# A change to a kernel

A Trainium2 kernel in raw Bass. Each change is traced through the code before it is run; then its result is given, and at the end why.

## The inputs

From the reference program:

~~~python
kernel_name = 'mk_decoder_postln_d2_seqx_r4_91c077'
~~~

The reference program's inputs, by name, type and shape:

~~~text
x: float32 [8, 256, 512]
ctx_2048: float32 [8, 256, 512]
mask_BxSxS2_ff0: float32 [8, 256, 256]
L0_attn_Wq: float32 [512, 2048]
L0_attn_Wk: float32 [512, 1024]
L0_attn_Wv: float32 [512, 1024]
L0_attn_Wg: float32 [512, 8]
L0_attn_Wc: float32 [2048, 512]
L0_attn_bc: float32 [512]
L0_ffn_w_router: float32 [512, 128]
L0_ffn_w_gate: float32 [512, 2048]
L0_ffn_w_up: float32 [512, 2048]
L0_ffn_w_down: float32 [256, 512]
L0_ffn_amplitudes: float32 [128, 8, 2]
L0_ffn_expert_scale: float32 [128]
L0_ffn_shared_w_gate: float32 [512, 512]
L0_ffn_shared_w_up: float32 [512, 512]
L0_ffn_shared_w_down: float32 [512, 512]
L1_attn_Wq: float32 [512, 512]
L1_attn_Wk: float32 [128, 512]
L1_attn_Wv: float32 [128, 512]
L1_attn_memory: float32 [128, 128]
L1_attn_memory_norm: float32 [128, 1]
L1_attn_memory_weight: float32 [1]
L1_xattn_wq: float32 [512, 512]
L1_xattn_bq: float32 [512]
L1_xattn_wk: float32 [512, 512]
L1_xattn_bk: float32 [512]
L1_xattn_wv: float32 [512, 512]
L1_xattn_bv: float32 [512]
L1_xattn_wo: float32 [512, 512]
L1_xattn_bo: float32 [512]
L1_ffn_router_w: float32 [8, 512]
L1_ffn_down_w: float32 [8, 16, 512]
L1_ffn_up_w: float32 [8, 512, 16]
~~~

## The kernel

This version passes the check below. Parts that the changes do not touch are left out, as marked.

~~~python
from contextlib import ExitStack
import numpy as np
import concourse.bass as bass
from concourse import mybir
F32 = mybir.dt.float32
F32R = mybir.dt.float32r
BF16 = mybir.dt.bfloat16
I32 = mybir.dt.int32
ALU = mybir.AluOpType
ACTF = mybir.ActivationFunctionType
AX = mybir.AxisListType
NT = 16
NP = 4
KC = 4
MAGIC = 12582912.0
NEG = -1.0e30
class Queue:
    def __init__(self, sem):
        self.sem, self.n, self.ops, self.seen, self.last = sem, 0, [], {}, None
    def wait(self, *tokens):
        for t in tokens:
            if t is None:
                continue
            sem, value = t
            if self.seen.get(sem.name, 0) < value:
                self.seen[sem.name] = value
                self.ops.append(["wait", (sem, value), {}, None])
    def put(self, name, *a, **k):
        self.ops.append([name, a, k, None])
        self.last = self.ops[-1]
    def mark(self):
        if self.last is None:
            return None
        if self.last[3] is None:
            self.n += 1
            self.last[3] = (self.sem, 1, self.n)
        return (self.sem, self.last[3][2])
    def step(self):
        t = self.mark()
        self.wait(t)
        return t
    def replay(self, calls, eng):
        for name, a, k, inc in self.ops:
            if name == "wait":
                eng.wait_ge(a[0], a[1])
                continue
            i = calls[name](*a, **k)
            if inc is not None:
                i.then_inc(inc[0], inc[1])
class Banks:
    def __init__(self, pe):
        self.pe, self.busy, self.free, self.age, self.clock = pe, [False] * 8, [()] * 8, list(range(-8, 0)), 0
    def take(self, n=1):
        starts = [b for b in range(0, 8, n) if not any(self.busy[b:b + n])]
        b = min(starts, key=lambda s: max(self.age[s:s + n]))
        for i in range(b, b + n):
            self.busy[i] = True
            self.pe.wait(*self.free[i])
        return b
    def give(self, b, n, *tokens):
        self.clock += 1
        for i in range(b, b + n):
            self.busy[i], self.free[i], self.age[i] = False, tokens, self.clock
def decoder(nc, d, out):
    ctx = ExitStack()
    with ctx:
        sems = [0]
        def sem(name):
            return ctx.enter_context(nc.semaphore(name))
        PE, ACT, DVE, POOL, SP = (Queue(sem(n)) for n in ("s_pe", "s_act", "s_dve", "s_pool", "s_sp"))
        QS = (PE, ACT, DVE, POOL)
        PS = ctx.enter_context(nc.psum_tensor("PS", [128, 8, 512], F32))
        banks = Banks(PE)
        def load(dst, src, after=()):
            SP.wait(*after)
            sems[0] += 1
            s = sem(f"s_d{sems[0]}")
            SP.put("dma", dst, src)
            SP.last[3] = (s, 16, 16)
            return (s, 16)
        def tensor(stack, name, shape, dt=F32):
            return stack.enter_context(nc.sbuf_tensor(name, shape, dt))
        def fence():
            marks = [q.mark() for q in QS]
            for q in (*QS, SP):
                q.wait(*[m for m in marks if m is not None and not (q is not SP and m[0].name == q.sem.name)])
            return marks
        xN = tensor(ctx, "xN", [128, NT, 512])
        XH = tensor(ctx, "XH", [128, KC, 2048], F32R)
        XL = tensor(ctx, "XL", [128, KC, 2048], F32R)
        idF = tensor(ctx, "idF", [128, 128])
        onesF = tensor(ctx, "onesF", [128, 128])
        idB = tensor(ctx, "idB", [128, 128], BF16)
        st = tensor(ctx, "st", [128, 4, 6])
# ... lines 95 to 99 left out
        tx = [None] * NT
        POOL.put("memset", idF[:, :], 0.0)
        POOL.put("memset", onesF[:, :], 1.0)
        POOL.step()
# ... lines 104 to 107 left out
        t_const = POOL.mark()
        def split(dh, dl, src, *after, lo=None):
            ACT.wait(*after)
            ACT.put("activation", dh, src, ACTF.Copy)
            th = ACT.mark()
            q = lo or DVE
            q.wait(th, *after)
            q.put("tensor_tensor", dl, src, dh.bitcast(F32), ALU.subtract)
            return th, q.mark()
        def mm3(o, s, m, first, last, pick_s, pick_m):
            sh, sl = s
            mh, ml = m
            for i, (a, b) in enumerate(((sh, mh), (sh, ml), (sl, mh))):
                PE.put("matmul", o, pick_s(a), pick_m(b), start=first and i == 0, stop=last and i == 2)
        def norm(tiles, *after):
            DVE.wait(*after)
            n = len(tiles)
            for i, t in enumerate(tiles):
                DVE.wait(tx[t])
                DVE.put("bn_stats", st[:, i, :], xN[:, t, :])
            DVE.step()
            for i, t in enumerate(tiles):
                DVE.put("bn_aggr", mv[:, i, :], st[:, i, :])
            DVE.step()
            DVE.put("tensor_scalar", nv[:, 0:n], mv[:, 0:n, 1], 1e-5, None, ALU.add)
            DVE.step()
            DVE.put("tensor_scalar", ny[:, 0:n].bitcast(I32), nv[:, 0:n].bitcast(I32), -0.5, float(0x5f3759df),
                    ALU.mult, ALU.add)
            DVE.step()
            for _ in range(4):
                DVE.put("tensor_tensor", na[:, 0:n], ny[:, 0:n], ny[:, 0:n], ALU.mult)
                DVE.step()
                DVE.put("scalar_tensor_tensor", out=nb[:, 0:n], in0=na[:, 0:n], scalar=-0.5, in1=nv[:, 0:n],
                        op0=ALU.mult, op1=ALU.mult)
                DVE.step()
                DVE.put("scalar_tensor_tensor", out=ny[:, 0:n], in0=nb[:, 0:n], scalar=1.5, in1=ny[:, 0:n],
                        op0=ALU.add, op1=ALU.mult)
                DVE.step()
            for i, t in enumerate(tiles):
                DVE.put("tensor_scalar", xN[:, t, :], xN[:, t, :], mv[:, i, 0:1], ny[:, i:i + 1],
                        ALU.subtract, ALU.mult)
                tx[t] = DVE.mark()
        def add_to_x(t, src, *after):
            DVE.wait(tx[t], *after)
            DVE.put("tensor_tensor", xN[:, t, :], src, xN[:, t, :], ALU.add)
            tx[t] = DVE.mark()
            return tx[t]
        def turn(tiles, kc):
            b = banks.take()
            PE.wait(t_const)
            for i, t in enumerate(tiles):
                PE.wait(tx[t])
                PE.put("transpose", PS[:, b, i * 128:(i + 1) * 128], xN[:, t, kc * 128:(kc + 1) * 128], idF[:, :])
            return b, PE.mark()
        def turn_split(p, tX):
            toks = []
            for kc in range(KC):
                b, t = turn(range(4 * p, 4 * p + 4), kc)
                c = slice(512 * p, 512 * p + 512)
                th, tl = split(XH[:, kc, c], XL[:, kc, c], PS[:, b, :], t)
                banks.give(b, 1, tl)
                toks += [th, tl]
            tX[p] = toks
        def attention(units, mode, sc, Pb, Tb, nmb, mxb, evac):
            causal = mode == "causal"
            W = 384 if causal else 512
# ... lines 174 to 179 left out
            group = [None]
            def scores(u, i):
                b = banks.take(2)
                PE.wait(*u["after"])
# ... lines 184 to 186 left out
                src = PS[:, b:b + 2, :]
                DVE.wait(t, free_p[i % len(Pb)])
                if u.get("mask") is not None:
                    u["mask"](b, mx)
# ... lines 191 to 197 left out
                tn = DVE.mark()
                ACT.wait(tn, free_p[i % len(Pb)])
                for r, a, c0, w in rows:
                    ACT.put("activation", pb[:, a, c0:c0 + w], src[:, a, c0:c0 + w], ACTF.Exp,
# ... lines 202 to 205 left out
            def turns(i, te):
# ... lines 207 to 214 left out
                q = evac(i)
                q.wait(tt, free_t[i % len(Tb)])
                if q is ACT:
                    q.put("activation", tb[:, :, 0:W], PS[:, b:b + 2, 0:W], ACTF.Copy)
# ... lines 219 to 222 left out
                return tc
            def values(u, i, tc):
                tb = Tb[i % len(Tb)]
                if u["first"]:
                    group[0] = banks.take()
                b = group[0]
                PE.wait(tc)
                for a, q, o, blocks in u["values"]:
                    for n, (c, v) in enumerate(blocks):
                        PE.put("matmul", PS[:, b, o:o + v.shape[1]], tb[:, a, c:c + 128], v,
                               start=n == 0, stop=n == len(blocks) - 1)
                tp = PE.mark()
                free_t[i % len(Tb)] = tp
                if u["last"] is not None:
                    banks.give(b, 1, u["last"](b, tp))
# ... lines 238 to 246 left out
        with ExitStack() as ph:
            W = lambda name, shape, dt=F32: tensor(ph, name, shape, dt)
            gQK, gV, gC = W("gQK", [128, KC, 384]), W("gV", [128, KC, 256]), W("gC", [128, 2, 512])
            QKH, QKL = W("QKH", [128, KC, 384], F32R), W("QKL", [128, KC, 384], F32R)
            VH, VL = W("VH", [128, KC, 256], F32R), W("VL", [128, KC, 256], F32R)
            CH, CL = W("CH", [128, 2, 512], F32R), W("CL", [128, 2, 512], F32R)
            V = W("V", [128, NT, 2, 130])
            qk = W("qk", [128, 3, 512])
            A = W("A", [128, 2, 3, 128])
            E = W("E", [128, 2, 384])
# ... lines 257 to 262 left out
            MSK, UT, DM = W("MSK", [128, 128]), W("UT", [128, 256]), W("DM", [128, 2, 128])
# ... lines 264 to 322 left out
            def weights_qk(t, *after):
                ACT.wait(*after)
                POOL.wait(*after)
                t_w["qk"] = split(QKH[:, :, :], QKL[:, :, :], gQK[:, :, :], t, lo=POOL)
            def weights_v(t, *after):
                ACT.wait(*after)
                POOL.wait(*after)
                t_w["v"] = split(VH[:, :, :], VL[:, :, :], gV[:, :, :], t, lo=POOL)
            def weights_c(t, *after):
                ACT.wait(*after)
                POOL.wait(*after)
                t_w["c"] = split(CH[:, :, :], CL[:, :, :], gC[:, :, :], t, lo=POOL)
# ... lines 335 to 337 left out
            S = {"qkb": None, "B": None, "E": None, "C": [None, None], "D": None, "Er": None, "yN": [None, None],
# ... lines 339 to 341 left out
            SC = 128.0 ** -0.5
# ... lines 343 to 489 left out
            N = len(steps)
# ... lines 491 to 516 left out
        with ExitStack() as ph:
            W = lambda name, shape, dt=F32: tensor(ph, name, shape, dt)
            cT = [W(f"cT{i}", [128, KC, 512]) for i in range(2)]
            cN = W("cN", [128, 4, 512])
            qT = [W(f"qT{i}", [128, KC, 512]) for i in range(2)]
            Vc = [W(f"Vc{i}", [128, 4, 16, 33]) for i in range(2)]
            Pb = [W(f"Pb{i}", [128, 2, 384]) for i in range(3)]
            Tb = [W(f"Tb{i}", [128, 2, 384]) for i in range(3)]
            mxb = [W(f"mxb{i}", [128, 4]) for i in range(3)]
            nmb = [W(f"nmb{i}", [128, 4]) for i in range(3)]
            oN = [W(f"oN{i}", [128, 2, 16, 32]) for i in range(2)]
            rc = W("rc", [128, 8, 1])
            NG = W("NG", [128, 128], BF16)
            NGf = W("NGf", [128, 128])
            POOL.put("memset", NGf[:, :], 0.0)
            for i in range(2):
                POOL.put("memset", Vc[i][:, :, :, 32:33], 1.0)
            POOL.step()
            POOL.put("affine_select", out=NGf[:, :], in_=NGf[:, :], compare_op=ALU.is_ge, fill=NEG, base=0,
                     pattern=[[-1, 128]], channel_multiplier=1)
            POOL.step()
            POOL.put("tensor_copy", NG[:, :], NGf[:, :])
            t_ng = POOL.mark()
            t_used = [None, None]
            t_o = [None, None]
            SC2 = 32.0 ** -0.5
            for p in range(NP):
                z = p % 2
                tc_ = load(cT[z][:, :, :], d["cT"][:, :, 512 * p:512 * p + 512], after=(t_used[z],))
                tn_ = load(cN[:, :, :], d["c"][:, 4 * p:4 * p + 4, :], after=(POOL.mark(),))
                POOL.wait(tn_, t_used[z])
                POOL.put("tensor_copy", Vc[z][:, :, :, 0:32], cN[:, :, :].rearrange("p t (h c) -> p t h c", h=16))
                tv = POOL.mark()
                tqs = []
                for kc in range(KC):
                    b, t = turn(range(4 * p, 4 * p + 4), kc)
                    q = (ACT, DVE)[kc % 2]
                    q.wait(t, t_used[z])
                    if q is ACT:
                        q.put("activation", qT[z][:, kc, :], PS[:, b, :], ACTF.Copy)
                    else:
                        q.put("tensor_copy", qT[z][:, kc, :], PS[:, b, :])
                    tqs.append(q.mark())
                    banks.give(b, 1, tqs[-1])
                units = []
                for j in (0, 1):
                    for hp in range(8):
                        def sc_(b, j=j, hp=hp, z=z):
                            for a in (0, 1):
                                h = 2 * hp + a
                                kc, r = h // 4, 32 * (h % 4)
                                q0 = 256 * j
                                qs, ks = qT[z][r:r + 32, kc, :], cT[z][r:r + 32, kc, :]
                                PE.put("matmul", PS[:, b + a, 0:128], qs[:, q0:q0 + 128], ks[:, q0:q0 + 128],
                                       start=True, stop=False, skip_group_check=True)
                                PE.put("matmul", PS[:, b + a, 0:128], idB[:, :], NG[:, :],
                                       start=False, stop=True, skip_group_check=True)
                                PE.put("matmul", PS[:, b + a, 128:256], qs[:, q0 + 128:q0 + 256], ks[:, q0:q0 + 128],
                                       start=True, stop=True, skip_group_check=True)
                                PE.put("matmul", PS[:, b + a, 256:384], qs[:, q0 + 128:q0 + 256], ks[:, q0 + 128:q0 + 256],
                                       start=True, stop=False, skip_group_check=True)
                                PE.put("matmul", PS[:, b + a, 256:384], idB[:, :], NG[:, :],
                                       start=False, stop=True, skip_group_check=True)
                        vals = []
                        for a in (0, 1):
                            h = 2 * hp + a
                            hh = h % 4
                            v0, v1 = Vc[z][:, 2 * j, h, :], Vc[z][:, 2 * j + 1, h, :]
                            vals.append((a, 0, hh * 33, [(0, v0)]))
                            vals.append((a, 1, (4 + hh) * 33, [(128, v0), (256, v1)]))
                        def last(b, tp, j=j, hp=hp, p=p):
                            v = PS[:, b, 0:264].rearrange("p (s c) -> p s c", s=8)
                            DVE.wait(tp, t_o[j])
                            DVE.put("reciprocal", rc[:, :, :], v[:, :, 32:33])
                            DVE.step()
                            h0 = 4 * (hp // 2)
                            for q in (0, 1):
                                DVE.put("tensor_tensor", oN[j][:, q, h0:h0 + 4, :], v[:, 4 * q:4 * q + 4, 0:32],
                                        rc[:, 4 * q:4 * q + 4, :].broadcast_to([128, 4, 32]), ALU.mult)
                            t = DVE.mark()
                            if hp == 7:
                                DVE.step()
                                for q in (0, 1):
                                    add_to_x(4 * p + 2 * j + q, oN[j][:, q, :, :].rearrange("p h c -> p (h c)"))
                                norm([4 * p + 2 * j, 4 * p + 2 * j + 1])
                            return t
                        units.append(dict(after=[tc_, tv, t_ng, *tqs], scores=sc_, values=vals, first=hp % 2 == 0,
                                          last=last if hp % 2 else None))
                attention(units, "causal", SC2, Pb, Tb, nmb, mxb, lambda i: (ACT, DVE)[i % 2])
                t_used[z] = PE.mark()
            fence()
        with ExitStack() as ph:
            W = lambda name, shape, dt=F32: tensor(ph, name, shape, dt)
            sg = [W(f"sg{i}", [128, KC, 512]) for i in range(2)]
            WH = [W(f"WH{i}", [128, KC, 512], F32R) for i in range(2)]
            WL = [W(f"WL{i}", [128, KC, 512], F32R) for i in range(2)]
# ... lines 613 to 616 left out
            DH, DL = W("DH", [128, 6, 512], F32R), W("DL", [128, 6, 512], F32R)
# ... lines 618 to 638 left out
            for p in range(NP):
                turn_split(p, tX)
            with ExitStack() as rt:
# ... lines 642 to 648 left out
                for p in range(NP):
                    b = banks.take()
                    PE.wait(*tr, *tX[p])
                    for i in range(4):
                        for kc in range(KC):
# ... lines 654 to 714 left out
            def fetch(k):
                name, i = names[k]
                src = d[name] if i is None else d[name][i]
                tl_[k] = load(sg[k % 2][:, :, :], src, after=tw[k - 2] if k >= 2 else tr)
            def split_w(k):
                ACT.wait(tdone[k - 2] if k >= 2 else t_router)
                POOL.wait(tdone[k - 2] if k >= 2 else t_router)
                tw[k] = split(WH[k % 2][:, :, :], WL[k % 2][:, :, :], sg[k % 2][:, :, :], tl_[k], lo=POOL)
# ... lines 723 to 768 left out
            def down(t, toks):
                nonlocal tT
                b = banks.take()
                PE.wait(*toks, *td_)
                for c in range(6):
                    mm3(PS[:, b, :], (tH, tL), (DH, DL), c == 0, c == 5, lambda a: a[:, c, :], lambda a: a[:, c, :])
                tT = PE.mark()
                banks.give(b, 1, add_to_x(t, PS[:, b, :], tT))
                if t % 4 == 3:
                    norm(range(t - 3, t + 1))
# ... lines 779 to 820 left out
        with ExitStack() as ph:
            W = lambda name, shape, dt=F32: tensor(ph, name, shape, dt)
            wst = W("wst", [128, KC, 768])
            WH, WL = W("aWH", [128, KC, 768], F32R), W("aWL", [128, KC, 768], F32R)
# ... lines 825 to 860 left out
            for p in range(NP):
                turn_split(p, tX)
            tu = None
            for p in range(NP):
                c = slice(512 * p, 512 * p + 512)
                tq = []
                for m in range(6):
                    b = banks.take()
                    PE.wait(*tw, *tX[p])
                    for kc in range(KC):
                        mm3(PS[:, b, :], (WH, WL), (XH, XL), kc == 0, kc == KC - 1,
# ... lines 872 to 899 left out
                    else:
# ... lines 901 to 906 left out
                        for i in range(4):
                            PE.put("transpose", PS[:, b, 128 * i:128 * i + 128], vT[:, 128 * i:128 * i + 128], idF[:, :])
                        ACT.wait(PE.mark(), t_on, tu)
                        ACT.put("activation", Vc[:, :, :, 0:16], PS[:, b, :].rearrange("p (t h c) -> p t h c", t=4, h=8),
                                ACTF.Copy)
# ... lines 912 to 935 left out
                for j in (0, 1):
                    for m in range(4):
                        for r in range(4):
                            def sc_(b, j=j, m=m, r=r):
                                rows = slice(32 * r, 32 * r + 32)
                                for q in (0, 1):
                                    PE.put("matmul", PS[:, b + q, :], qT[rows, m, 256 * j + 128 * q:256 * j + 128 * q + 128],
                                           kEO[rows, j, :, :].rearrange("p e k -> p (e k)"), start=True, stop=True)
                            vals = []
                            for q in (0, 1):
                                for e in (0, 1):
                                    h = 2 * r + e
                                    vals.append((q, q, (8 * q + h) * 17,
                                                 [(256 * e + 128 * k, Vc[:, 2 * j + k, h, :]) for k in (0, 1)]))
                            def last(b, tp, j=j, m=m, p=p):
                                v = PS[:, b, 0:272].rearrange("p (s c) -> p s c", s=16)
                                DVE.wait(tp, DVE.mark())
                                DVE.put("reciprocal", rc[:, :, :], v[:, :, 16:17])
                                DVE.step()
                                DVE.put("tensor_scalar", rc2[:, :, :], rc[:, :, :], w0[:, 0:1], None, ALU.mult)
                                DVE.step()
                                for q in (0, 1):
                                    DVE.put("tensor_tensor", oN[2 * (j % 2) + q][:, m, :, :], v[:, 8 * q:8 * q + 8, 0:16],
                                            rc2[:, 8 * q:8 * q + 8, :].broadcast_to([128, 8, 16]), ALU.mult)
                                t = DVE.mark()
                                if m == 3:
                                    DVE.step()
                                    for q in (0, 1):
                                        add_to_x(4 * p + 2 * j + q,
                                                 oN[2 * (j % 2) + q][:, :, :, :].rearrange("p m h c -> p (m h c)"))
                                    norm([4 * p + 2 * j, 4 * p + 2 * j + 1])
                                return t
# ... lines 968 to 972 left out
        with ExitStack() as ph:
            W = lambda name, shape, dt=F32: tensor(ph, name, shape, dt)
            wst = [W(f"xst{i}", [128, KC, 512]) for i in range(2)]
            WKH, WKL = W("WKH", [128, KC, 512], F32R), W("WKL", [128, KC, 512], F32R)
            WVH, WVL = W("WVH", [128, KC, 512], F32R), W("WVL", [128, KC, 512], F32R)
            qw, ow = W("qw", [128, KC, 512], BF16), W("ow", [128, KC, 512], BF16)
            qtmp, qb = W("qtmp", [128, 512]), W("qb", [128, 512], BF16)
            sw, so = W("sw", [128, 4]), W("so", [128, 4])
            soB, boB, bvB = W("soB", [128, 512]), W("boB", [128, 512]), W("bvB", [128, 512])
# ... lines 982 to 1009 left out
            INV = float(np.float32(1.0 / np.sqrt(32)))
            DVE.put("tensor_scalar", bqs[:, :], bq[:, :], INV, None, ALU.mult)
            t_bqs = DVE.mark()
            tqb = [None]
            def quantise(src, s_out, *after):
                DVE.wait(*after)
                DVE.put("tensor_reduce", s_out, src, AX.X, ALU.max, apply_absolute_value=True)
# ... lines 1017 to 1069 left out
            for p in range(NP):
# ... lines 1071 to 1121 left out
                for j in (0, 1):
                    t_m = load(mk[j][:, :, :], d["mask"][:, 4 * p + 2 * j:4 * p + 2 * j + 2, :], after=(tmk[j],))
                    units = []
                    for hp in range(8):
                        def sc_(b, j=j, hp=hp):
                            for a in (0, 1):
                                h = 2 * hp + a
                                rows = slice(32 * (h % 4), 32 * (h % 4) + 32)
                                for q in (0, 1):
                                    PE.put("matmul", PS[:, b + a, 256 * q:256 * q + 256],
                                           qT[rows, h // 4, 256 * j + 128 * q:256 * j + 128 * q + 128],
                                           kT[rows, h // 4, 256 * j:256 * j + 256], start=True, stop=True,
                                           skip_group_check=True)
                        def mask(b, mx, j=j, t_m=t_m):
                            DVE.wait(t_m)
                            v = PS[:, b:b + 2, :]
                            for a in (0, 1):
                                for q in (0, 1):
                                    s = v[:, a, 256 * q:256 * q + 256]
                                    DVE.put("tensor_tensor_reduce", out=s, in0=s, in1=mk[j][:, q, :], scale=1.0,
                                            scalar=-3.0e38, op0=ALU.add, op1=ALU.max,
                                            accum_out=mx[:, 2 * a + q:2 * a + q + 1])
                        vals = []
                        for a in (0, 1):
                            for q in (0, 1):
                                h = 2 * hp + a
                                vals.append((a, q, (4 * q + h % 4) * 33,
                                             [(256 * q + 128 * k, Vc[:, 2 * j + k, h, :]) for k in (0, 1)]))
                        def last(b, tp, j=j, hp=hp):
                            v = PS[:, b, 0:264].rearrange("p (s c) -> p s c", s=8)
                            DVE.wait(tp, DVE.mark())
                            DVE.put("reciprocal", rc[:, :, :], v[:, :, 32:33])
                            DVE.step()
                            h0 = 4 * (hp // 2)
                            for q in (0, 1):
                                DVE.put("tensor_tensor", oN[:, q, 32 * h0:32 * h0 + 128].rearrange("p (h c) -> p h c", h=4),
                                        v[:, 4 * q:4 * q + 4, 0:32], rc[:, 4 * q:4 * q + 4, :].broadcast_to([128, 4, 32]),
                                        ALU.mult)
                            return DVE.mark()
# ... lines 1161 to 1185 left out
        with ExitStack() as ph:
            W = lambda name, shape, dt=F32: tensor(ph, name, shape, dt)
            wst, ust = W("fst", [128, KC, 136]), W("ust", [128, 512])
            WH, WL = W("fWH", [128, KC, 136], F32R), W("fWL", [128, KC, 136], F32R)
            UH, UL = W("UH", [128, 512], F32R), W("UL", [128, 512], F32R)
# ... lines 1191 to 1211 left out
            for p in range(NP):
                turn_split(p, tX)
                c = slice(512 * p, 512 * p + 512)
                b = banks.take()
                PE.wait(*tw, *tX[p])
                for i in range(4):
                    for kc in range(KC):
# ... lines 1219 to 1278 left out
                norm(range(4 * p, 4 * p + 4))
                SP.wait(DVE.mark())
                sems[0] += 1
                s = sem(f"s_o{p}")
# ... lines 1283 to 1287 left out
                gates[("o", p)] = (s, 16)
            SP.wait(*[gates[("o", p)] for p in range(NP)])
        block = ctx.enter_context(nc.Block())
        @block.tensor
        def _(e):
            PE.replay({"matmul": e.matmul, "transpose": e.transpose}, e)
        @block.scalar
        def _(e):
            ACT.replay({"activation": e.activation}, e)
        @block.vector
        def _(e):
            DVE.replay({"tensor_tensor": e.tensor_tensor, "tensor_scalar": e.tensor_scalar, "tensor_copy": e.tensor_copy,
                        "scalar_tensor_tensor": e.scalar_tensor_tensor, "tensor_reduce": e.tensor_reduce,
                        "reciprocal": e.reciprocal, "memset": e.memset, "max": e.max, "match_replace": e.match_replace,
                        "bn_stats": e.bn_stats, "bn_aggr": e.bn_aggr,
                        "tensor_tensor_reduce": e.tensor_tensor_reduce}, e)
        @block.gpsimd
        def _(e):
            POOL.replay({"tensor_tensor": e.tensor_tensor, "tensor_scalar": e.tensor_scalar,
                         "tensor_copy": e.tensor_copy, "memset": e.memset, "affine_select": e.affine_select}, e)
        @block.sync
        def _(e):
            SP.replay({"dma": e.dma_start}, e)
def kernel(**inputs):
# ... lines 1312 to 1319 left out
    lay = {
        "x": tiles(x), "xT": tiles(x.T), "c": tiles(c), "cT": tiles(c.T),
        "mask": tiles(a["mask_BxSxS2_ff0"].reshape(2048, 256)),
# ... lines 1323 to 1344 left out
    for name, v in lay.items():
        v = _np.ascontiguousarray(v)
        arrays[f"in_{name}"] = v
        d[name] = nc.dram_tensor(f"in_{name}", v.shape, _mybir.dt.from_np(v.dtype), kind="ExternalInput").ap()
    out = nc.dram_tensor("out_0", (128, 16, 512), _mybir.dt.float32, kind="ExternalOutput").ap()
# ... lines 1350 to 1353 left out
~~~

## The check

Each version is built for the chip and then run in the instruction-level simulator with its race detector on. The run must end, and the outputs must be finite and agree with the reference within bounds. A version can fail by a data race, a semaphore race, a deadlock, NaN or inf, wrong values, a read of memory that it has not written, or a refusal by the build. The simulator fills memory that was never written with NaN and refuses most reads of bytes that still belong to an earlier tile.

## Change 1, to the kernel above

~~~diff
--- before.py
+++ after.py
@@ -86,11 +86,13 @@
                 q.wait(*[m for m in marks if m is not None and not (q is not SP and m[0].name == q.sem.name)])
             return marks
         xN = tensor(ctx, "xN", [128, NT, 512])
-        XH = tensor(ctx, "XH", [128, KC, 2048], F32R)
-        XL = tensor(ctx, "XL", [128, KC, 2048], F32R)
+        soB = tensor(ctx, "soB", [128, 512])
+        sw = tensor(ctx, "sw", [128, 4])
+        so = tensor(ctx, "so", [128, 4])
         idF = tensor(ctx, "idF", [128, 128])
         onesF = tensor(ctx, "onesF", [128, 128])
         idB = tensor(ctx, "idB", [128, 128], BF16)
+        onesel = tensor(ctx, "onesel", [128, 4, 32])
         st = tensor(ctx, "st", [128, 4, 6])
         mv = tensor(ctx, "mv", [128, 4, 2])
         nv = tensor(ctx, "nv", [128, 4])
@@ -100,11 +102,14 @@
         tx = [None] * NT
         POOL.put("memset", idF[:, :], 0.0)
         POOL.put("memset", onesF[:, :], 1.0)
+        POOL.put("memset", onesel[:, :, :], 0.0)
         POOL.step()
         POOL.put("affine_select", out=idF[:, :], in_=idF[:, :], compare_op=ALU.not_equal, fill=1.0,
                  base=0, pattern=[[-1, 128]], channel_multiplier=1)
         POOL.step()
         POOL.put("tensor_copy", idB[:, :], idF[:, :])
+        for i in range(4):
+            POOL.put("memset", onesel[:, i, i:i + 1], 1.0)
         t_const = POOL.mark()
         def split(dh, dl, src, *after, lo=None):
             ACT.wait(*after)
@@ -159,7 +164,7 @@
                 PE.wait(tx[t])
                 PE.put("transpose", PS[:, b, i * 128:(i + 1) * 128], xN[:, t, kc * 128:(kc + 1) * 128], idF[:, :])
             return b, PE.mark()
-        def turn_split(p, tX):
+        def turn_split(p, tX, XH, XL):
             toks = []
             for kc in range(KC):
                 b, t = turn(range(4 * p, 4 * p + 4), kc)
@@ -168,6 +173,104 @@
                 banks.give(b, 1, tl)
                 toks += [th, tl]
             tX[p] = toks
+        def drive(J, prep, s1, rows, st, pv, pv_at, fins):
+            acts = {}
+            def at(slot, order, f, *a):
+                acts.setdefault(slot, []).append((order, len(acts), f, a))
+            for j in range(J):
+                base = 8 * j
+                for i, f in enumerate(prep(j)):
+                    at(base - 15 + min(i, 6), 5 + i, f)
+                for u, o in enumerate((0, 1, 2, 2, 3, 4, 5, 5)):
+                    at(base - 8 + o, 0, s1, j, u)
+                at(base - 2, 0, rows, j)
+                for u in range(8):
+                    at(base + u, 1, st, j, u)
+                for g, u in enumerate(pv_at):
+                    at(base + u + 2, 2, pv, j, g)
+                for lag, f in fins:
+                    at(base + 7 + lag, 4, f, j)
+            for slot in sorted(acts):
+                for _, _, f, a in sorted(acts[slot], key=lambda x: (x[0], x[1])):
+                    f(*a)
+        keyed, row_room = {}, []
+        def sends(key, pairs, *after):
+            SP.wait(*after)
+            if key not in keyed:
+                keyed[key] = [sem("s_k%d" % len(keyed)), 0]
+            k = keyed[key]
+            for dst, src in pairs:
+                SP.put("dma", dst, src)
+                k[1] += 16
+                SP.last[3] = (k[0], 16, k[1])
+            return (k[0], k[1])
+        def add_pool(t, cols, src, *after):
+            POOL.wait(tx[t], *after)
+            POOL.put("tensor_tensor", xN[:, t, cols], src, xN[:, t, cols], ALU.add)
+            tx[t] = POOL.mark()
+            return tx[t]
+        def turn_batch(j, XH, XL, *after):
+            toks = []
+            for c in (0, 2):
+                b = banks.take()
+                PE.wait(t_const, tx[2 * j], tx[2 * j + 1])
+                for k in (0, 1):
+                    for i in (0, 1):
+                        PE.put("transpose", PS[:, b, 256 * k + 128 * i:256 * k + 128 * i + 128],
+                               xN[:, 2 * j + i, (c + k) * 128:(c + k) * 128 + 128], idF[:, :])
+                t = PE.mark()
+                DVE.wait(*after)
+                th, tl = split(XH[:, c:c + 2, :], XL[:, c:c + 2, :], PS[:, b, :].rearrange("p (a n) -> p a n", a=2),
+                               t, *after)
+                banks.give(b, 1, tl)
+                toks += [th, tl]
+            return toks
+        def stack_q(key, z, QH, QL, *after):
+            return sends(key, [(z[32 * r:32 * r + 32, :, :].rearrange("r (m i) t -> r i m t", i=4)[:, i, :, :].bitcast(F32),
+                                s[32 * i:32 * i + 32, :, :].bitcast(F32))
+                               for r, s in enumerate((QH, QH, QL)) for i in range(4)], *after)
+        def maxima(key, M, mh, ml, z, t, *after):
+            b = banks.take()
+            PE.wait(t, t_const)
+            for q in (0, 1):
+                PE.put("transpose", PS[0:16, b, 128 * q:128 * q + 128], M[:, q, :], idF[:, :])
+            t = PE.mark()
+            ACT.wait(t, *after)
+            ACT.put("activation", mh[:, :], PS[0:16, b, 0:256], ACTF.Copy, scale=-1.0)
+            th = ACT.mark()
+            DVE.wait(th, *after)
+            DVE.put("scalar_tensor_tensor", out=ml[:, :], in0=PS[0:16, b, 0:256], scalar=-1.0, in1=mh[:, :].bitcast(F32),
+                    op0=ALU.mult, op1=ALU.subtract)
+            tl = DVE.mark()
+            banks.give(b, 1, tl)
+            r = nc.dram_tensor("rows%d" % len(row_room), (2, 16, 256), F32, kind="Internal").ap()
+            row_room.append(r)
+            t1 = sends((key, "w"), [(r[i], s[:, :].bitcast(F32)) for i, s in enumerate((mh, ml))], th, tl)
+            return t, sends((key, "r"), [(z[96:98, :, :].bitcast(F32), r)], t1, *after)
+        def finish32(bd, nT, dT, rc, oN, *after):
+            ACT.wait(PE.mark(), *after)
+            ACT.put("activation", dT[:, :], PS[:, bd, 0:256], ACTF.Copy)
+            t = ACT.mark()
+            banks.give(bd, 1, t)
+            b = banks.take(2)
+            b1 = banks.take()
+            PE.wait(t, *after)
+            for q in (0, 1):
+                PE.put("transpose", PS[:, b1, 128 * q:128 * q + 128], dT[:, 128 * q:128 * q + 128], idF[:, :])
+            for q in (0, 1):
+                for g in range(4):
+                    PE.put("transpose", PS[:, b + q, 128 * g:128 * g + 128], nT[:, g, 128 * q:128 * q + 128], idF[:, :])
+            tp = PE.mark()
+            DVE.wait(tp, *after)
+            DVE.put("reciprocal", rc[:, :, :, 0].rearrange("p q (g i) -> p q i g", g=4),
+                    PS[:, b1, 0:256].rearrange("p (q i r) -> p q i r", q=2, i=4)[:, :, :, 0:4])
+            t = DVE.step()
+            banks.give(b1, 1, t)
+            for q in (0, 1):
+                DVE.put("tensor_tensor", oN[:, q, :, :], PS[:, b + q, :].rearrange("p (h c) -> p h c", h=16),
+                        rc[:, q, :, :].broadcast_to([128, 16, 32]), ALU.mult)
+            banks.give(b, 2, DVE.mark())
+            return tp
         def attention(units, mode, sc, Pb, Tb, nmb, mxb, evac):
             causal = mode == "causal"
             W = 384 if causal else 512
@@ -246,6 +349,7 @@
                     values(units[i - 2], i - 2, tc[i - 2])
         with ExitStack() as ph:
             W = lambda name, shape, dt=F32: tensor(ph, name, shape, dt)
+            XH, XL = W("aXH", [128, KC, 2048], F32R), W("aXL", [128, KC, 2048], F32R)
             gQK, gV, gC = W("gQK", [128, KC, 384]), W("gV", [128, KC, 256]), W("gC", [128, 2, 512])
             QKH, QKL = W("QKH", [128, KC, 384], F32R), W("QKL", [128, KC, 384], F32R)
             VH, VL = W("VH", [128, KC, 256], F32R), W("VL", [128, KC, 256], F32R)
@@ -516,97 +620,132 @@
             fence()
         with ExitStack() as ph:
             W = lambda name, shape, dt=F32: tensor(ph, name, shape, dt)
-            cT = [W(f"cT{i}", [128, KC, 512]) for i in range(2)]
-            cN = W("cN", [128, 4, 512])
-            qT = [W(f"qT{i}", [128, KC, 512]) for i in range(2)]
-            Vc = [W(f"Vc{i}", [128, 4, 16, 33]) for i in range(2)]
-            Pb = [W(f"Pb{i}", [128, 2, 384]) for i in range(3)]
-            Tb = [W(f"Tb{i}", [128, 2, 384]) for i in range(3)]
-            mxb = [W(f"mxb{i}", [128, 4]) for i in range(3)]
-            nmb = [W(f"nmb{i}", [128, 4]) for i in range(3)]
-            oN = [W(f"oN{i}", [128, 2, 16, 32]) for i in range(2)]
-            rc = W("rc", [128, 8, 1])
-            NG = W("NG", [128, 128], BF16)
-            NGf = W("NGf", [128, 128])
+            QH, QL = W("cQH", [128, KC, 256], F32R), W("cQL", [128, KC, 256], F32R)
+            qs = [W(f"cqs{i}", [98, 16, 256], F32R) for i in range(3)]
+            ks = [W(f"cks{i}", [98, 16, 256], F32R) for i in range(3)]
+            kr = [W(f"ckr{i}", [96, 8, 256]) for i in range(2)]
+            V = [W(f"cV{i}", [128, 2, 512]) for i in range(3)]
+            PT = [W(f"cPT{i}", [128, 2, 384]) for i in range(6)]
+            nT, dT = W("cnT", [128, 4, 256]), W("cdT", [128, 256])
+            M = [W(f"cM{i}", [128, 2, 16]) for i in range(2)]
+            mh, ml = W("cmh", [16, 256], F32R), W("cml", [16, 256], F32R)
+            oN = W("coN", [128, 2, 16, 32])
+            rc = W("crc", [128, 2, 16, 1])
+            NGf = W("NGf", [128, 256])
+            NG, NGT = W("NG", [128, 128], BF16), W("NGT", [128, 256], BF16)
             POOL.put("memset", NGf[:, :], 0.0)
-            for i in range(2):
-                POOL.put("memset", Vc[i][:, :, :, 32:33], 1.0)
+            for z in range(3):
+                DVE.put("memset", ks[z][96:98, :, :].bitcast(F32), 1.0)
+            t_on = DVE.mark()
+            POOL.step()
+            POOL.put("affine_select", out=NGf[:, 0:128], in_=NGf[:, 0:128], compare_op=ALU.is_ge, fill=NEG, base=0,
+                     pattern=[[-1, 128]], channel_multiplier=1)
+            POOL.step()
+            POOL.put("tensor_copy", NG[:, :], NGf[:, 0:128])
+            POOL.step()
+            POOL.put("memset", NGf[:, :], 0.0)
             POOL.step()
             POOL.put("affine_select", out=NGf[:, :], in_=NGf[:, :], compare_op=ALU.is_ge, fill=NEG, base=0,
-                     pattern=[[-1, 128]], channel_multiplier=1)
+                     pattern=[[0, 2], [1, 128]], channel_multiplier=-1)
             POOL.step()
-            POOL.put("tensor_copy", NG[:, :], NGf[:, :])
+            POOL.put("tensor_copy", NGT[:, :], NGf[:, :])
             t_ng = POOL.mark()
-            t_used = [None, None]
-            t_o = [None, None]
             SC2 = 32.0 ** -0.5
-            for p in range(NP):
-                z = p % 2
-                tc_ = load(cT[z][:, :, :], d["cT"][:, :, 512 * p:512 * p + 512], after=(t_used[z],))
-                tn_ = load(cN[:, :, :], d["c"][:, 4 * p:4 * p + 4, :], after=(POOL.mark(),))
-                POOL.wait(tn_, t_used[z])
-                POOL.put("tensor_copy", Vc[z][:, :, :, 0:32], cN[:, :, :].rearrange("p t (h c) -> p t h c", h=16))
-                tv = POOL.mark()
-                tqs = []
-                for kc in range(KC):
-                    b, t = turn(range(4 * p, 4 * p + 4), kc)
-                    q = (ACT, DVE)[kc % 2]
-                    q.wait(t, t_used[z])
-                    if q is ACT:
-                        q.put("activation", qT[z][:, kc, :], PS[:, b, :], ACTF.Copy)
-                    else:
-                        q.put("tensor_copy", qT[z][:, kc, :], PS[:, b, :])
-                    tqs.append(q.mark())
-                    banks.give(b, 1, tqs[-1])
-                units = []
-                for j in (0, 1):
-                    for hp in range(8):
-                        def sc_(b, j=j, hp=hp, z=z):
-                            for a in (0, 1):
-                                h = 2 * hp + a
-                                kc, r = h // 4, 32 * (h % 4)
-                                q0 = 256 * j
-                                qs, ks = qT[z][r:r + 32, kc, :], cT[z][r:r + 32, kc, :]
-                                PE.put("matmul", PS[:, b + a, 0:128], qs[:, q0:q0 + 128], ks[:, q0:q0 + 128],
-                                       start=True, stop=False, skip_group_check=True)
-                                PE.put("matmul", PS[:, b + a, 0:128], idB[:, :], NG[:, :],
-                                       start=False, stop=True, skip_group_check=True)
-                                PE.put("matmul", PS[:, b + a, 128:256], qs[:, q0 + 128:q0 + 256], ks[:, q0:q0 + 128],
-                                       start=True, stop=True, skip_group_check=True)
-                                PE.put("matmul", PS[:, b + a, 256:384], qs[:, q0 + 128:q0 + 256], ks[:, q0 + 128:q0 + 256],
-                                       start=True, stop=False, skip_group_check=True)
-                                PE.put("matmul", PS[:, b + a, 256:384], idB[:, :], NG[:, :],
-                                       start=False, stop=True, skip_group_check=True)
-                        vals = []
-                        for a in (0, 1):
-                            h = 2 * hp + a
-                            hh = h % 4
-                            v0, v1 = Vc[z][:, 2 * j, h, :], Vc[z][:, 2 * j + 1, h, :]
-                            vals.append((a, 0, hh * 33, [(0, v0)]))
-                            vals.append((a, 1, (4 + hh) * 33, [(128, v0), (256, v1)]))
-                        def last(b, tp, j=j, hp=hp, p=p):
-                            v = PS[:, b, 0:264].rearrange("p (s c) -> p s c", s=8)
-                            DVE.wait(tp, t_o[j])
-                            DVE.put("reciprocal", rc[:, :, :], v[:, :, 32:33])
-                            DVE.step()
-                            h0 = 4 * (hp // 2)
-                            for q in (0, 1):
-                                DVE.put("tensor_tensor", oN[j][:, q, h0:h0 + 4, :], v[:, 4 * q:4 * q + 4, 0:32],
-                                        rc[:, 4 * q:4 * q + 4, :].broadcast_to([128, 4, 32]), ALU.mult)
-                            t = DVE.mark()
-                            if hp == 7:
-                                DVE.step()
-                                for q in (0, 1):
-                                    add_to_x(4 * p + 2 * j + q, oN[j][:, q, :, :].rearrange("p h c -> p (h c)"))
-                                norm([4 * p + 2 * j, 4 * p + 2 * j + 1])
-                            return t
-                        units.append(dict(after=[tc_, tv, t_ng, *tqs], scores=sc_, values=vals, first=hp % 2 == 0,
-                                          last=last if hp % 2 else None))
-                attention(units, "causal", SC2, Pb, Tb, nmb, mxb, lambda i: (ACT, DVE)[i % 2])
-                t_used[z] = PE.mark()
+            T = {}
+            tkr = [(), ()]
+            def prep(j):
+                z = j % 3
+                def loads():
+                    T["V", j] = sends(("cV", z), [(V[z][:, :, :], d["c"][:, 2 * j:2 * j + 2, :])], T.get(("pv", j - 3)))
+                    for c in (0, 1):
+                        T["kr", c] = sends(("ckr", c), [(kr[c][32 * r:32 * r + 32, :, :],
+                                                        d["cS"][:, 8 * c:8 * c + 8, 256 * j:256 * j + 256])
+                                                       for r in range(3)], *tkr[c])
+                def queries():
+                    toks = turn_batch(j, QH, QL, T.get(("q", j - 1)))
+                    T["q", j] = stack_q(("cq", z), qs[z], QH, QL, *toks, T.get(("st", j - 3)))
+                def keys(c):
+                    h = slice(8 * c, 8 * c + 8)
+                    ACT.wait(T["kr", c], T.get(("st", j - 3)))
+                    ACT.put("activation", ks[z][0:96, h, :], kr[c][:, :, :], ACTF.Copy)
+                    th = ACT.mark()
+                    POOL.wait(th, T["kr", c], POOL.mark())
+                    POOL.put("tensor_tensor", ks[z][32:64, h, :], kr[c][32:64, :, :], ks[z][32:64, h, :].bitcast(F32),
+                             ALU.subtract)
+                    tl = POOL.step()
+                    tkr[c] = (th, tl)
+                    T["k", j, c] = (th, tl)
+                return [loads, queries, lambda: keys(0), lambda: keys(1)]
+            def s1(j, u):
+                z = j % 3
+                b = banks.take(2)
+                PE.wait(T["q", j], *T["k", j, u // 4], t_ng)
+                for a in (0, 1):
+                    h = 2 * u + a
+                    for q in (0, 1):
+                        PE.put("matmul", PS[:, b + a, 256 * q:256 * q + 256], qs[z][0:96, h, 128 * q:128 * q + 128],
+                               ks[z][0:96, h, :], start=True, stop=True, skip_group_check=True)
+                        PE.put("matmul", PS[:, b + a, 384 * q:384 * q + 128], idB[:, :], NG[:, :],
+                               start=False, stop=True, skip_group_check=True)
+                DVE.wait(PE.mark(), T.get(("m", j - 2)))
+                DVE.put("tensor_reduce", M[j % 2][:, 0, 2 * u:2 * u + 2], PS[:, b:b + 2, 0:128], AX.X, ALU.max)
+                DVE.put("tensor_reduce", M[j % 2][:, 1, 2 * u:2 * u + 2], PS[:, b:b + 2, 256:512], AX.X, ALU.max)
+                T["s", j] = DVE.mark()
+                banks.give(b, 2, T["s", j])
+            def rows(j):
+                T["m", j], T["r", j] = maxima(("cr", 0), M[j % 2], mh, ml, qs[j % 3], T["s", j], T.get(("r", j - 1)),
+                                              T.get(("st", j - 3)))
+            def stt(j, u):
+                z = j % 3
+                b = banks.take(2)
+                PE.wait(T["r", j], t_on)
+                for a in (0, 1):
+                    h = 2 * u + a
+                    PE.put("matmul", PS[:, b + a, 0:256], ks[z][0:98, h, 128:256], qs[z][0:98, h, :],
+                           start=True, stop=True, skip_group_check=True)
+                    PE.put("matmul", PS[:, b + a, 256:512], ks[z][0:98, h, 0:128], qs[z][0:98, h, :],
+                           start=False, stop=True, skip_group_check=True)
+                    PE.put("matmul", PS[:, b + a, 128:384], idB[:, :], NGT[:, :],
+                           start=False, stop=True, skip_group_check=True)
+                t = PE.mark()
+                T["st", j] = t
+                n = 8 * j + u
+                ACT.wait(t, T.get(("pt", n - 6)))
+                ACT.put("activation", PT[n % 6][:, :, :], PS[:, b:b + 2, 128:512], ACTF.Exp, scale=SC2)
+                T["e", n] = ACT.mark()
+                banks.give(b, 2, T["e", n])
+            def pv(j, g):
+                if g == 0:
+                    T["den"] = banks.take()
+                bd, b = T["den"], banks.take()
+                n = 8 * j + 2 * g
+                PE.wait(T["e", n + 1], T["V", j])
+                for o, w in ((b, None), (bd, g)):
+                    for kt in (1, 0):
+                        for i in range(4):
+                            h = 4 * g + i
+                            p = PT[(n + i // 2) % 6][:, i % 2, :]
+                            PE.put("matmul", PS[32 * i:32 * i + 32, o, 128 * kt:256],
+                                   V[j % 3][:, kt, 32 * h:32 * h + 32] if w is None else onesel[:, g, :],
+                                   p[:, 0:128] if kt else p[:, 128:384], start=kt == 1 and (w is None or g == 0),
+                                   stop=True, skip_group_check=True)
+                t = PE.mark()
+                T["pt", n] = T["pt", n + 1] = T["pv", j] = t
+                ACT.wait(t, T.get(("f", j - 1)))
+                ACT.put("activation", nT[:, g, :], PS[:, b, 0:256], ACTF.Copy)
+                T["n", j] = ACT.mark()
+                banks.give(b, 1, T["n", j])
+            def fin(j):
+                T["f", j] = finish32(T["den"], nT, dT, rc, oN, T["n", j], T.get(("f", j - 1)), T.get(("x", j - 1)))
+                for q in (0, 1):
+                    T["x", j] = add_pool(2 * j + q, slice(0, 512), oN[:, q, :, :].rearrange("p h c -> p (h c)"), DVE.mark())
+                if j % 2:
+                    norm(range(2 * j - 2, 2 * j + 2))
+            drive(8, prep, s1, rows, stt, pv, (1, 3, 5, 7), ((3, fin),))
             fence()
         with ExitStack() as ph:
             W = lambda name, shape, dt=F32: tensor(ph, name, shape, dt)
+            XH, XL = W("bXH", [128, KC, 2048], F32R), W("bXL", [128, KC, 2048], F32R)
             sg = [W(f"sg{i}", [128, KC, 512]) for i in range(2)]
             WH = [W(f"WH{i}", [128, KC, 512], F32R) for i in range(2)]
             WL = [W(f"WL{i}", [128, KC, 512], F32R) for i in range(2)]
@@ -637,7 +776,7 @@
             DVE.put("tensor_scalar", mixS[:, :], am2[:, :], ms[:, 0:1], es[:, 0:1], ALU.mult, ALU.mult)
             t_mix = DVE.mark()
             for p in range(NP):
-                turn_split(p, tX)
+                turn_split(p, tX, XH, XL)
             with ExitStack() as rt:
                 Wr = lambda name, shape, dt=F32: tensor(rt, name, shape, dt)
                 rH, rL = WH[1][:, :, 0:128], WL[1][:, :, 0:128]
@@ -820,6 +959,7 @@
             fence()
         with ExitStack() as ph:
             W = lambda name, shape, dt=F32: tensor(ph, name, shape, dt)
+            XH, XL = W("cXH", [128, KC, 2048], F32R), W("cXL", [128, KC, 2048], F32R)
             wst = W("wst", [128, KC, 768])
             WH, WL = W("aWH", [128, KC, 768], F32R), W("aWL", [128, KC, 768], F32R)
             qT = W("aqT", [128, 4, 512])
@@ -859,7 +999,7 @@
             POOL.put("memset", Vc[:, :, :, 16:17], 1.0)
             t_on = POOL.mark()
             for p in range(NP):
-                turn_split(p, tX)
+                turn_split(p, tX, XH, XL)
             tu = None
             for p in range(NP):
                 c = slice(512 * p, 512 * p + 512)
@@ -972,13 +1112,13 @@
             fence()
         with ExitStack() as ph:
             W = lambda name, shape, dt=F32: tensor(ph, name, shape, dt)
+            XH, XL = W("dXH", [128, KC, 2048], F32R), W("dXL", [128, KC, 2048], F32R)
             wst = [W(f"xst{i}", [128, KC, 512]) for i in range(2)]
             WKH, WKL = W("WKH", [128, KC, 512], F32R), W("WKL", [128, KC, 512], F32R)
             WVH, WVL = W("WVH", [128, KC, 512], F32R), W("WVL", [128, KC, 512], F32R)
             qw, ow = W("qw", [128, KC, 512], BF16), W("ow", [128, KC, 512], BF16)
             qtmp, qb = W("qtmp", [128, 512]), W("qb", [128, 512], BF16)
-            sw, so = W("sw", [128, 4]), W("so", [128, 4])
-            soB, boB, bvB = W("soB", [128, 512]), W("boB", [128, 512]), W("bvB", [128, 512])
+            boB, bvB = W("boB", [128, 512]), W("bvB", [128, 512])
             bq, bk, bqs = W("bq", [128, 4]), W("bk", [128, 4]), W("bqs", [128, 4])
             sxa = W("sxa", [128, 4])
             sr = W("sr", [128, 1])
@@ -1185,6 +1325,7 @@
             fence()
         with ExitStack() as ph:
             W = lambda name, shape, dt=F32: tensor(ph, name, shape, dt)
+            XH, XL = W("fXH", [128, KC, 2048], F32R), W("fXL", [128, KC, 2048], F32R)
             wst, ust = W("fst", [128, KC, 136]), W("ust", [128, 512])
             WH, WL = W("fWH", [128, KC, 136], F32R), W("fWL", [128, KC, 136], F32R)
             UH, UL = W("UH", [128, 512], F32R), W("UL", [128, 512], F32R)
@@ -1210,7 +1351,7 @@
             t_r = POOL.mark()
             gates = {}
             for p in range(NP):
-                turn_split(p, tX)
+                turn_split(p, tX, XH, XL)
                 c = slice(512 * p, 512 * p + 512)
                 b = banks.take()
                 PE.wait(*tw, *tX[p])
@@ -1319,6 +1460,7 @@
     wq, wk, wv, wc = (a["L0_attn_" + n] for n in ("Wq", "Wk", "Wv", "Wc"))
     lay = {
         "x": tiles(x), "xT": tiles(x.T), "c": tiles(c), "cT": tiles(c.T),
+        "cS": c.T.reshape(16, 32, 2048).transpose(1, 0, 2),
         "mask": tiles(a["mask_BxSxS2_ff0"].reshape(2048, 256)),
         "Wqk": _np.stack([tiles(_np.concatenate([wq[:, 256 * g:256 * g + 256], wk[:, 128 * g:128 * g + 128]], 1))
                           for g in range(8)]),
~~~

### Trace

1. The diff, in order.
   - Outer tensors: `XH`/`XL` leave the outer scope. `soB`, `sw`, `so` and `onesel` [128,4,32] enter it.
   - POOL setup: `onesel` is zeroed, then given four ones.
   - `turn_split` takes `XH, XL`. Helpers `drive`, `sends`, `add_pool`, `turn_batch`, `stack_q`, `maxima` and `finish32` are added.
   - Phase 2 is rewritten: transposed scores, `qs`/`ks` rings of 3, `PT` ring of 6, keyed DMA semaphores, DRAM rows.
   - Five other phases get their own `XH`/`XL`. Phase 5 loses its local `soB`, `sw`, `so`. The host adds `cS`.

2. `onesel`: the zero memset is followed by two `POOL.step()` waits before `onesel[:, i, i:i+1]` is set to 1.0. `t_const` marks the last of those. PE takes `t_const` in `turn_batch`, before any `pv`, which closes it.

3. Space in phase 2, per partition:
   - QH, QL 8 KiB; qs 48; ks 48; kr 16; V 12; PT 18.
   - nT and dT 5; mh and ml 2; oN 4; NGf 1; the rest about 1.2. That is about 163 KiB.
   - Outside: xN 32, soB 2, constants and statistics about 2, so about 199 KiB against roughly 208.

   Other phases grow by at most about 2.6 KiB. Their totals include omitted tensors and cannot be formed. Net semaphores: 10 keys replace 8 loads.

4. Schedule by `drive`. For j=0, loads are at slot -15, queries -14, keys -13 and -12, `s1` -8 to -3, `rows` -2, `stt` 0 to 7, `pv` 3, 5, 7, 9, and `fin` 10. For j=3 all add 24, so loads sit at 9; for j=7, `fin` is at 66. Does load(3) see the last `pv(0)`? Both are at slot 9, and order 2 precedes order 5, so `T["pv", 0]` is final. Queries(3) at 10 and keys(3) at 11 and 12 follow `stt(0,7)` at slot 7. Every token is created before its waiter, so no wait points forward and no cycle of waits arises.

5. Keyed semaphores: can a later increment meet an older wait?
   - `("cq", z)` gains 12*16 = 192 for j=0. The j=3 DMAs raise it to 384 only after SP waits `T["st",0]`, and PE waited for 192 before that. ACT and DVE waited on q(0) in queries(1), upstream too.
   - `("cV", z)` reuse waits for `pv(j-3)`.
   - `("ckr", c)` gains 48 each time; reuse waits for `(th, tl)`, whose ACT and POOL instructions had both waited on it.
   - The `"w"` key is awaited only by SP. The `"r"` key at j+1 follows PE transposes at slot 8j+6, after PE's wait at slot 8j; ACT and DVE also wait for r(j) before producing the next rows.

   Each wait uses the full total, never a partial DMA count, so the shared-semaphore hazard described by the Trainium skill under "Why a DMA increments its semaphore by 16 and not by 1" does not arise.

6. Operand stacks. `qs` rows are QH, QH, QL. `ks` rows are KH, KL (POOL overwrites 32:64 with `kr - ks` after `th`), KH. The sum is QH·KH + QH·KL + QL·KH. Head h = 4m+i comes from QH partitions 32i and chunk m, and `rearrange("r (m i) t -> r i m t")` selects the same h. `cS` is [32,16,2048], giving [32,8,256] per copy. Rows 96:98 hold the negative maximum high and low in `qs`, and ones in `ks`. `PE.wait(T["r", j], t_on)` covers both before the 98-row read.

7. Score banks. In `s1`, q=0 starts at 0:256, the mask adds on 0:128, q=1 starts at 256:512, and the mask adds on 384:512. Does the second start erase data? It clears bits only, and the first half receives no further matmul. Maxima read 0:128 and 256:512, the allowed keys. In `stt`, start at 0:256 sets those bits; 256:512 is overwritten on clear bits; the mask adds on 128:384, exactly the two diagonal blocks. PSUM's rule of one `first_mm` per shared bank is kept. `NGT` keeps query >= key, with partition as key, as needed.

8. The `NGT` select uses a pattern of [0,2],[1,128] on a 256-column output. Element counts match at 256. Whether the builder also wants equal dimension counts is not shown; nothing printed contradicts it.

9. `pv`. `PT` columns 0:128 are key tile 1 with query tile 1, and 128:384 are key tile 0 with both query tiles. Matmul kt=1 writes 128:256 with start; kt=0 writes 0:256, overwriting 0:128 and adding on 128:256. Four outputs lie at partitions 0, 32, 64, 96, separate quadrants. Denominator: only g=0 starts, and later groups add one nonzero row g while zeros reach the other rows. Head 4g+i therefore has its denominator on partition 32i+g.

10. `PT` ring. Exp n at slot n is read by `pv` at n+3 for even n. Exp n+6 waits `T["pt", n]`, so n=0, 20 and 56 behave alike. `nT` is rewritten only after `T["f", j-1]`; fin(j-1) at 8j+2 precedes pv(j,0) at 8j+3.

11. `finish32`. The denominator view `(q i r)`[0:4] gives r=g, and `rc` viewed as `p q i g` stores at 4g+i, the same head as numerator columns 128g+32i. Does the bank choice run out? `den` is given back first, then a pair and one more are taken, while all other users have given theirs. During `pv` only `den` is held long, leaving three even pairs. ACT and DVE readers of a bank are serialized: DVE in `maxima` and `split` waits `th`.

12. `oN` and `rc` reuse waits `T["x", j-1]`, and that POOL add waited on the DVE mark. `norm` waits each `tx[t]`. `M[j%2]` waits `m(j-2)`. `mh` and `ml` wait for r(j-1), whose issue waited for the write DMAs. Row storage in DRAM is fresh for each j, and the read waits `t1`.

13. Removed and moved names. `turn_split`'s printed callers all pass the new pair. The tensor names for `XH`/`XL` differ per phase. `st` for `norm` is not rebound, because the phase function is `stt`. Stages partly left out may use `XH`; that cannot be checked and is not held against the version.

14. Weighing. No certain fault appears. The riskiest new access is the reuse of `qs[z]`, rows 96:98 included, by DMA; it is closed by the `T.get(("st", j - 3))` waits. Residual risk lies in build rules for bitcast F32R operands, the select pattern and unseen space totals. The forecast is a pass.

Verdict before the run: it passes the check (chance of passing: 77 in 100).

### Result

The version passed the check.

## Why change 1 passed

A near version failed with a data race:

~~~text
RaceCondition: Serialization hazard (Pool instruction with Q7 core 2 reading SBUF partitions 32-47 then Pool instruction with Q7 core 0 reading SBUF partitions 32-47): the earlier instruction is Pool instruction #318 and engine Pool is only synchronized with Pool instructions through #317 when the current instruction issues; two Q7 cores both reading, or both writing, the same 16 SBUF partitions at the same time can corrupt data and hang the Pool engine (seen on trn2 hardware). Make the Pool engine wait for the earlier instruction's completion before it issues the current one.
Earlier instruction:
[cut]
~~~

From that version to this one:

~~~diff
--- before.py
+++ after.py
@@ -670,8 +670,8 @@
                     ACT.put("activation", ks[z][0:96, h, :], kr[c][:, :, :], ACTF.Copy)
                     th = ACT.mark()
-                    POOL.wait(th, T["kr", c])
+                    POOL.wait(th, T["kr", c], POOL.mark())
                     POOL.put("tensor_tensor", ks[z][32:64, h, :], kr[c][32:64, :, :], ks[z][32:64, h, :].bitcast(F32),
                              ALU.subtract)
-                    tl = POOL.mark()
+                    tl = POOL.step()
                     tkr[c] = (th, tl)
                     T["k", j, c] = (th, tl)
~~~

The place most easily broken is the Pool subtraction in `keys(c)`: `POOL.put("tensor_tensor", ks[z][32:64, h, :], kr[c][32:64, :, :], ...)`. It starts at partition 32, and Q7 cores are counted from the operand's start, so core 0 works on partitions 32-47. A Pool instruction started at partition 0, such as the 128-partition adds in `add_pool`, serves partitions 32-47 with core 2. The near version's message reports this kind of pair: core 2 reading 32-47, then core 0 reading 32-47, with Pool synchronized only through #317 while the earlier instruction is #318. It names no source lines; the later one is likely this subtraction, the only printed Pool operation that starts at 32.

In the passing version `POOL.wait(th, T["kr", c], POOL.mark())` marks the last Pool instruction and waits for it before the subtraction. `tl = POOL.step()` waits for the subtraction itself, so the next full-height Pool operation, such as `add_pool`, cannot overlap it in the other direction. The near version had neither: `POOL.wait(th, T["kr", c])` waited only for ACT and the DMA, and `POOL.mark()` only attached an increment. The rule comes from the message. The Trainium skill on GPSIMD adds that consecutive Pool instructions are no barrier between cores.

On a chip. No chip run of this version is shown, and a pass in the simulator leaves that open.

The trace in hindsight. The forecast was right, but no step decided this case: the Pool core hazard was never tested. Step 6 says only "POOL overwrites 32:64 with `kr - ks` after `th`" and passes over `POOL.mark()` and `POOL.step()`.

Step 14 names "reuse of `qs[z]`" as the riskiest access; the near run failed on two Pool instructions at partitions 32-47.

Step 5 says "Each wait uses the full total"; reuse is ordered as it says. Step 9's zero-row accumulation agrees with the code. Step 7's account of what each start clears does too, but its sentence "PSUM's rule of one `first_mm` per shared bank is kept" is false for `s1`: both `q=0` and `q=1` issue a matmul with `start=True` in bank `b + a`. That is safe for the reason step 7 gives earlier: a start clears bits, not data, and the first half receives no further matmul.

The pass settles for the builder and simulator the doubts over the select pattern, the bitcast F32R operands, unseen space totals and unseen uses of `XH`.

To carry over. When a change adds a Pool compute instruction whose operands start at a partition other than 0, check that Pool waits for its preceding Pool instruction before it, and for it before the next one with a different start.
